# A change to a kernel

A Trainium2 kernel in raw Bass. Each change is traced through the code before it is run; then its result is given, and at the end why.

## The inputs

The reference program's inputs, by name, type and shape:

~~~text
L0_attn_x: float32 [8, 256, 128]
L0_attn_Wq: float32 [1024, 128]
L0_attn_Wk: float32 [1024, 128]
L0_attn_Wv: float32 [2048, 128]
L0_attn_Wb: float32 [16, 128]
L0_attn_Wa: float32 [16, 128]
L0_attn_A_log: float32 [16]
L0_attn_dt_bias: float32 [16]
L0_attn_Wo: float32 [128, 2048]
L0_attn_conv_q: float32 [1024, 4]
L0_attn_conv_k: float32 [1024, 4]
L0_attn_conv_v: float32 [2048, 4]
L0_ffn_weight: float32 [128, 128]
L1_attn_wq: float32 [128, 128]
L1_attn_wk: float32 [32, 128]
L1_attn_wv: float32 [32, 128]
L1_attn_wo: float32 [128, 128]
L1_ffn_Wr: float32 [8, 128]
L1_ffn_Wg: float32 [8, 512, 128]
L1_ffn_Wu: float32 [8, 512, 128]
L1_ffn_Wd: float32 [8, 128, 512]
~~~

## The kernel

This version passes the check below. Parts that the changes do not touch are left out, as marked.

~~~python
import concourse.bass as bass
from concourse import mybir
from contextlib import ExitStack
F32 = mybir.dt.float32
BF16 = mybir.dt.bfloat16
U32 = mybir.dt.uint32
ALU = mybir.AluOpType
ACT = mybir.ActivationFunctionType
AX = mybir.AxisListType
NB, T, D = 8, 256, 128
H, DK, DV = 16, 64, 128
NE, DFF = 8, 512
NP = NB // 2
NT = 16
GH = 2
NG = H // GH
NJ = GH * 4
NN = NP * NG
RK = 10
LAG = 9
# ... lines 21 to 27 stand in the diff
def program(nc, x_d, wqkv_d, conv_d, wab_d, gate_d, wo_d, sgn_d, lay2_d, wex_d,
            ident_d, bmask_d, emask_d, lmask_d, sel_d, reset_d, out_d):
    with ExitStack() as ctx:
        def sb(name, shape, dt=F32):
            return ctx.enter_context(nc.sbuf_tensor(name, shape, dt))
        def sem(name):
            return ctx.enter_context(nc.semaphore(name))
        D2 = [ctx.enter_context(nc.psum_tensor(f"pair{i}", [128, 1024], F32)) for i in range(2)]
        bank = [D2[i // 2][:, 512 * (i % 2):512 * (i % 2) + 512] for i in range(4)]
        bank += [ctx.enter_context(nc.psum_tensor(f"bank{i}", [128, 512], F32)) for i in range(4, 8)]
        X = sb("X", [128, NT, 128])
        ident = sb("ident", [128, 128])
# ... lines 40 to 62 left out
        YF = sb("YF", [128, NJ, 128])
        YP = sb("YP", [128, NJ, 64])
        XP = sb("XP", [128, NJ, 64])
        SU = sb("SU", [128, 512])
        su2 = SU[:, :].rearrange("p (r x t) -> p r x t", r=16, x=2)
        sub, tmp = su2[:, :, 0, :], su2[:, :, 1, :]
        diag = SU[:, 0:496:33]
# ... lines 70 to 74 left out
        idle = sb("idle", [128, 512], BF16)
        ones = sb("ones", [128, 32])
        spare = sb("spare", [128, 2])
        ST = sb("ST", [128, 8, 32])
# ... lines 79 to 96 stand in the diff
        RR = sb("RR", [128, 2, 4, GH])
# ... lines 98 to 105 stand in the diff
        tri = kyf[:, 520:584].rearrange("p (a b) -> p a b", a=8)
        first, full, order = kyf[:, 584:592], kyf[:, 592:600], kyf[:, 600:600 + NS]
        lane0 = kyf[:, 623:624]
# ... lines 109 to 111 left out
        PT = [[KQf[:, 4096 + 1024 * u:5120 + 1024 * u] for u in range(6)],
              [WQ[:, 1024 * u:1024 * u + 1024] for u in range(4)] + [AMf[:, 6144 + 1024 * u:7168 + 1024 * u] for u in range(2)]]
# ... lines 114 to 116 left out
        ONESM = flat(conv[:, :, :]).rearrange("p (m e) -> p m e", m=4)
        Qy, Q1, Q2 = kcf[:, 0:512], kcf[:, 512:768].bitcast(BF16), kcf[:, 768:1024].bitcast(BF16)
        Q3 = kyf[:, 624:880].bitcast(BF16)
        Ky = [KQf[0:32, 4096:4608]] + [vyf[0:32, 0:512]] * 3
        K1 = [a.bitcast(BF16) for a in [KQf[0:32, 4608:4864]] + [vyf[0:32, 512:768]] * 3]
        K2, K3 = emask[0:32, 0:256].bitcast(BF16), idle[0:32, 0:512]
        MX = [SM[:, 5632 + 32 * i:5664 + 32 * i].rearrange("p (x c g m) -> p x c g m", x=2, c=2, g=2) for i in range(2)]
        MY = [SM[:, 5696 + 16 * i:5712 + 16 * i] for i in range(2)]
        MXP = [[SM[:, o:o + 24].bitcast(BF16).rearrange("p (c k) -> p c k", c=2) for o in (5728 + 48 * i, 5752 + 48 * i)] for i in range(2)]
# ... lines 126 to 138 stand in the diff
        Ab = XPf[:, 384:416].bitcast(BF16).rearrange("p (t e) -> p t e", t=8)
        S1, W12 = XPf[:, 416:424], [XPf[:, 424 + 16 * i:440 + 16 * i].rearrange("p (k t) -> p k t", k=2) for i in range(2)]
# ... lines 141 to 143 left out
        CM2 = PPf[:, 72:256].rearrange("p (i e) -> p i e", i=NS)
        EID = PPf[:, 256:256 + NS]
        POS = [PPf[:, 280 + 16 * i:296 + 16 * i].bitcast(U32).rearrange("p (k t) -> p k t", k=2) for i in range(2)]
        IW = [PPf[:, 312 + NS * i:312 + NS * i + NS].bitcast(U32) for i in range(2)]
        (l_x, l_id, l_wq, l_cv, l_wab, l_gate, l_mask, l_wo) = (
            sem(f"l_{n}") for n in ("x", "id", "wq", "cv", "wab", "gate", "mask", "wo"))
        l_aw, l_zero, l_rep = sem("l_aw"), sem("l_zero"), [sem(f"l_rep{q}") for q in range(NP)]
        s_out = sem("s_out")
        s_set, s_zero, s_gexp = sem("s_set"), sem("s_zero"), sem("s_gexp")
        s_nst, s_nvar, s_nrs, s_nxn, s_ntr, s_nxT = (
            sem(f"s_n{n}") for n in ("st", "var", "rs", "xn", "tr", "xT"))
        s_kproj, s_kcopy, s_ktap, s_kfin, s_ksq, s_ksel = (
            sem(f"s_k{n}") for n in ("proj", "copy", "tap", "fin", "sq", "sel"))
        s_kconv, s_vconv = [sem("s_kconv0"), sem("s_kconv1")], [sem("s_vconv0"), sem("s_vconv1")]
        s_vproj, s_vcopy, s_vtap, s_vfin, s_vtr, s_vV = (
            sem(f"s_v{n}") for n in ("proj", "copy", "tap", "fin", "tr", "V"))
        s_gab, s_gd, s_ga, s_gn, s_gl, s_gs = (sem(f"s_g{n}") for n in ("ab", "d", "a", "n", "l", "s"))
        s_mk, s_gk, s_exp, s_am = (sem(f"s_{n}") for n in ("mk", "gk", "exp", "am"))
        s_fr, s_fw, s_gw, s_kt, s_nq, s_qp, s_qn = (sem(f"s_{n}") for n in ("fr", "fw", "gw", "kt", "nq", "qp", "qn"))
        s_fb, s_fd = [sem("s_fb0"), sem("s_fb1")], [sem(f"s_fd{i}") for i in range(3)]
        s_bi, s_su, s_i0, s_iy, s_ix, s_ia, s_ip, s_ib, s_ic, s_in, s_id, s_yfd, s_yfo, s_yfc = (
            sem(f"s_{n}") for n in ("bi", "su", "i0", "iy", "ix", "ia", "ip", "ib", "ic", "in", "id", "yfd", "yfo", "yfc"))
        s_bo = [sem(f"s_bo{a}") for a in range(4)]
        s_u1p, s_u1, s_v2p, s_v2, s_u2p, s_u2 = (sem(f"s_{n}") for n in ("u1p", "u1", "v2p", "v2", "u2p", "u2"))
        s_o, s_ot, s_ms, s_mt, s_r1, s_r2, s_wo, s_x = (
            sem(f"s_{n}") for n in ("o", "ot", "ms", "mt", "r1", "r2", "wo", "x"))
        s_sgn, s_sgp, s_sgx = sem("s_sgn"), sem("s_sgp"), sem("s_sgx")
        s_one = sem("s_one")
        s_pp, s_p1, s_py, s_p2, s_p3, s_vz = (sem(f"s_{n}") for n in ("pp", "p1", "py", "p2", "p3", "vz"))
        s_un, s_em = [sem("s_un0"), sem("s_un1")], [sem("s_em0"), sem("s_em1")]
        s_tp, s_cm, s_ct, s_cq, l_mx, s_sm, s_dc, s_eo, s_xa = (
            sem(n) for n in ("s_tp", "s_cm", "s_ct", "s_cq", "l_mx", "s_sm", "s_dc", "s_eo", "s_xa"))
# ... lines 176 to 182 stand in the diff
        def squares_of(t):
            return (et, vc)[t // 2 % 2][:, t % 2, :] if t < NK0 else kc[:, t % 2, :]
        def ky_of(t):
            return (ky, vy)[t // 2 % 2 if t < NK0 else 0][:, t % 2]
        def kc_of(t):
            return (kc, qb)[t // 2 % 2 if t < NK0 else 0][:, t % 2, :]
# ... lines 189 to 227 left out
        TB = (53, 76)
        TILE = [TB[i // NS] + i % NS for i in range(NTL)]
# ... lines 230 to 237 left out
        def at_tick(t, *items):
            SIDE.setdefault(t, []).extend(items)
# ... lines 240 to 260 left out
        for q, b, per in ((1, 2, 6), (2, 11, 3), (3, 27, 3)):
            for i in range(len(REP)):
                at_tick(b + i // per, ("rep", q, i))
        for p in range(NP):
            b = 12 * p + 23
            at_tick(b, ("stats", ("ex", p)))
            at_tick(b + 1, ("scale", ("ex", p)))
            at_tick(b + 2, ("norm", ("ex", p)))
            at_tick(b + 3, ("router", p))
        for S in range(2):
# ... lines 271 to 273 left out
            at_tick(b + 2, ("route", S, 2))
            at_tick(b + 3, ("route", S, 3))
# ... lines 276 to 284 stand in the diff
            at_tick(TILE[i], ("G", i))
        for i in range(NTL):
            at_tick(TILE[i] + 1, ("Y", i))
# ... lines 288 to 299 stand in the diff
            items = []
            for ch in range(2):
# ... lines 302 to 312 left out
            return items + SIDE.get(t, [])
# ... lines 314 to 356 left out
        NS_SET = 8
# ... lines 358 to 361 left out
        def _(e):
            e.dma_start(X[:, :, :], x_d.rearrange("b (c p) d -> p (b c) d", p=128)).then_inc(l_x, 16)
            e.dma_start(ident[:, :], ident_d).then_inc(l_id, 16)
# ... lines 365 to 386 left out
            def exponents(n):
# ... lines 388 to 391 left out
                for i in range(3):
# ... lines 393 to 404 left out
                    e.dma_start(ER[q % 5].rearrange("p (x t) -> p x t", t=w),
                                rows.unsqueeze(0).to_broadcast([128, 512 // w, w])).then_inc(s_fd[i], 16)
            def spread(n):
# ... lines 408 to 412 left out
                for hh in range(GH):
                    e.dma_start(FB[64 * hh:64 * hh + 64, sl, :],
                                fscr[p % 2, GH * g + hh:GH * g + hh + 1, :].to_broadcast([64, 512])).then_inc(s_fb[sl], 16)
            def blocks(n):
# ... lines 417 to 424 left out
                for a in range(4):
                    e.wait_ge(s_bo[a], 16 * n + 16)
                    rows = scratch[a].rearrange("(m c) r t -> m c (r t)", c=3)
                    for h in range(2):
                        e.dma_start(SU[32 * a + 8 * h:32 * a + 8 * h + 8, 0:496], rows[:, 0:2, 528 * h:528 * h + 496]).then_inc(s_bi, 16)
# ... lines 430 to 441 stand in the diff
                    if q == 0:
                        e.wait_ge(s_fw, 16 * NP)
                        e.wait_ge(s_gw, 16 * NP)
                        e.wait_ge(s_qp, NP)
                        e.wait_ge(s_one, 1)
                    elif q == 1:
                        e.wait_ge(s_am, 6 * NN)
                        e.wait_ge(s_gk, 3 * NN)
                        e.wait_ge(s_one, 3)
# ... lines 451 to 461 left out
            def item(kind, *a):
# ... lines 463 to 470 left out
                elif kind == "load":
                    i, = a
# ... lines 473 to 478 stand in the diff
                    e.dma_start(XSR[i % NX], xs_d[i // NS][128 * (i % NS):128 * (i % NS) + 128, :]).then_inc(l_xs[i % NX], 16)
                elif kind == "wgt":
                    i, = a
                    e.wait_ge(s_ix2, 2 * (i // NS) + 2)
                    if i >= 6:
                        e.wait_ge(s_y, i - 5)
                    else:
                        e.wait_ge(s_x, 8 * NN)
# ... lines 487 to 496 stand in the diff
                    e.dma_start(out_d[t // 2, (t % 2) * 128:(t % 2) * 128 + 128, :], X[:, t, :]).then_inc(s_out, 16)
            factors(0)
# ... lines 499 to 520 left out
        def _(e):
            def norm(key, b, sm, value):
                i = NI[key]
                e.wait_ge(s_nxn, i + 1)
                if sm is None:
                    second_bank(value)
                elif i != 1:
                    e.wait_ge(sm, value)
# ... lines 529 to 535 stand in the diff
                p = gap(s, "gates")
                if p is not None:
                    e.wait_ge(s_gd, 7 * p + 2)
                key = gap(s, "norm")
                if key is not None:
                    e.wait_ge(s_nxT, NI[key] + 1)
# ... lines 542 to 641 left out
            def half(a, lv, odd):
# ... lines 643 to 723 left out
            def out(n, hh):
# ... lines 725 to 734 left out
                for bt in range(2):
                    e.matmul(b[:, bt * 256:bt * 256 + 256], U[:, hh, 2 * bt, :], AM[:, hh, bt, 512:768],
                             start=True, stop=False, skip_group_check=True)
                    ins = e.matmul(b[:, bt * 256 + 128:bt * 256 + 256], U[:, hh, 2 * bt + 1, :], AM[:, hh, bt, 384:512],
                                   start=False, stop=True, skip_group_check=True)
# ... lines 740 to 746 stand in the diff
                ins.then_inc(s_ms, 1)
            def wout(n, hh):
# ... lines 749 to 779 left out
            for t in range(NK0):
# ... lines 781 to 789 left out
                if t == 2:
                    e.wait_ge(s_set, NS_SET - 1)
                    for o in (0, 32, 64):
                        e.matmul(bank[7][o:o + 32, :], identb[:, 0:32], idle[:, :], start=True, stop=True)
                    e.matmul(bank[4][:, :], identb[:, :], idle[:, :], start=True, stop=True)
# ... lines 795 to 801 left out
            def prep(kind, q):
                b = bank[bank_of((kind, q))]
# ... lines 804 to 810 stand in the diff
                    e.matmul(b[0:32, :], awk, x, start=True, stop=True).then_inc(s_pp, 1)
                else:
# ... lines 813 to 863 left out
            def values(kind, ch, q, c):
                if kind == "pv" and c == 0:
                    if q == 0 and ch == 0:
                        e.wait_ge(s_yfo, NN)
                        e.wait_ge(s_iy, 2 * NN)
                        e.wait_ge(s_one, 3)
# ... lines 870 to 890 left out
            def router(p):
                x = NORMS[NI["ex", p]][4]
# ... lines 893 to 897 left out
            def rank(S):
# ... lines 899 to 902 left out
                for t in range(8):
                    ins = e.matmul(b[:, t + 1:9, :], every, Ab[:, t:t + 1, :].to_broadcast([128, 8 - t, 8]), start=False, stop=t == 7,
                                   skip_group_check=True)
                ins.then_inc(s_rk, 1)
            def expert(kind, i):
                W = WR[i % 6]
# ... lines 909 to 915 stand in the diff
                        e.wait_ge(l_w[i % 6], 16 * (i // 6) + 16)
                    e.wait_ge(*free((kind, i)))
# ... lines 918 to 1012 left out
        def _(e):
            def norm(key):
# ... lines 1015 to 1018 left out
                return e.activation(home[:, 0:w * 128], b[:, 0:w * 128], ACT.Copy).then_inc(s_nxT, 1)
# ... lines 1020 to 1116 left out
            def u1(n):
# ... lines 1118 to 1120 left out
                e.activation(U[:, :, 0:4:2, :], bank[6][:, :].rearrange("p (h b n) -> p h b n", h=GH, b=2), ACT.Copy).then_inc(s_u1, 1)
            def u2(n):
                e.wait_ge(s_u2p, n + 1)
                e.activation(U[:, :, 1:4:2, :], bank[6][:, :].rearrange("p (h b n) -> p h b n", h=GH, b=2), ACT.Copy).then_inc(s_u2, 1)
            def ot(n, hh):
# ... lines 1126 to 1129 left out
                e.activation(OT(n)[:, hh, :], obank(n, hh)[:, :], ACT.Copy).then_inc(s_ot, 1)
            norm(("l0", 0))
            e.wait_ge(s_set, NS_SET - 1)
# ... lines 1133 to 1160 left out
            def item(kind, *a):
                if kind == "Q":
# ... lines 1163 to 1168 left out
                    e.activation(Q1, bank[bank_of((kind, q))][:, :], ACT.Copy).then_inc(s_p1, 1)
                elif kind == "QQ":
                    q, = a
                    e.wait_ge(s_py, 2 * q + 1)
                    e.activation(Q2, Qy, ACT.Copy).then_inc(s_p2, 1)
                elif kind == "K":
# ... lines 1175 to 1181 left out
                    e.activation(K1[q], bank[bank_of((kind, q))][0:32, :], ACT.Copy).then_inc(s_p1, 1)
                elif kind == "KK":
                    q, = a
                    e.wait_ge(s_py, 2 * q + 2)
                    e.activation(K2, Ky[q], ACT.Copy).then_inc(s_p2, 1)
                elif kind == "V":
                    q, = a
                    e.wait_ge(s_pp, 3 * q + 3)
                    e.wait_ge(s_one, 3 if q else 1)
# ... lines 1191 to 1197 left out
                elif kind == "turn":
# ... lines 1199 to 1202 left out
                    e.activation(MXT[ch][x], bank[7][0:24, 0:256], ACT.Copy).then_inc(s_cq, 1)
# ... lines 1204 to 1215 left out
                elif kind == "T":
                    i, = a
                    e.wait_ge(s_et, i + 1)
                    if i >= 2:
                        e.wait_ge(s_u, i - 1)
                    e.activation(XST[i % 2], bank[7][:, 0:128], ACT.Copy).then_inc(s_xt, 1)
# ... lines 1222 to 1225 left out
                        e.wait_ge(s_h, i - 1)
                    e.activation(RG[i % 2], bank[4][:, :], ACT.Relu).then_inc(s_rg, 1)
# ... lines 1228 to 1236 stand in the diff
                        item(*it)
            for s in range(LAG, NN + LAG + 3):
# ... lines 1239 to 1290 left out
        def _(e):
            def norm(key, part=0):
# ... lines 1293 to 1296 left out
                elif key[0] == "sg":
                    e.wait_ge(s_x, 8 * NG * (key[1] + 1))
                elif key[0] == "at":
                    e.wait_ge(s_sgx, key[1] + 1)
                elif key[0] == "ex":
                    e.wait_ge(s_xa, 2 * key[1] + 2)
                s = st[:, i % 2, :]
                st6, mv, rs = (s[:, o:o + k * 4].rearrange("p (k w) -> p k w", k=4) for o, k in ((0, 6), (24, 2), (32, 2)))
                if part < 2:
                    for k in range(w):
                        ins = e.bn_stats(st6[:, k, :], X[:, t0 + k, :])
# ... lines 1308 to 1315 left out
                e.tensor_scalar(rs[:, 0:w, 0], mv[:, 0:w, 1], 1e-5, None, ALU.add).then_inc(s_nvar, 1)
            def norm2(key):
                i = NI[key]
                _, _, t0, w, _ = NORMS[i]
                s = st[:, i % 2, :]
                mv, rs = (s[:, o:o + k * 4].rearrange("p (k w) -> p k w", k=4) for o, k in ((24, 2), (32, 2)))
                e.wait_ge(s_nrs, i + 1)
# ... lines 1323 to 1329 stand in the diff
                return kc_of(t).rearrange("p (b t) -> p b t", b=2)
            def v2(v):
                return vc[:, v % 2, :].rearrange("p (b t) -> p b t", b=2)
            def tap(c, y, ct, s_c, m, k):
                if k:
                    e.wait_ge(s_c, 3 * m + k)
                e.scalar_tensor_tensor(c, y[:, :, k:k + 256], conv[:, ct, k:k + 1], c, ALU.mult, ALU.add).then_inc(s_c, 1)
# ... lines 1337 to 1347 left out
            def gates1(p):
                e.wait_ge(s_gab, 2 * p + 2)
                b = bank[2]
                e.tensor_scalar(gx, b[0:80, :], gate[:, 1:2], None, ALU.add).then_inc(s_gd, 1)
                e.tensor_copy(gB, b[96:112, :]).then_inc(s_gd, 1)
            def gates2(p, k):
                d = 7 * p
                if k == 0:
                    e.wait_ge(s_ga, 6 * p + 6)
                    e.scalar_tensor_tensor(gl, gx, 0.0, gl, ALU.max, ALU.add).then_inc(s_gd, 1)
                elif k == 1:
                    e.wait_ge(s_gd, d + 3)
                    e.tensor_scalar(gl, gl, gate[:, 5:6], None, ALU.mult).then_inc(s_gd, 1)
                elif k == 2:
                    e.scalar_tensor_tensor(gE, gB, 0.0, gE, ALU.min, ALU.subtract).then_inc(s_gd, 1)
                elif k == 3:
                    e.wait_ge(s_gd, d + 4)
                    e.tensor_tensor_scan(gc, reset, gl, 0.0, ALU.mult, ALU.add).then_inc(s_gd, 1)
                else:
                    e.wait_ge(s_gd, d + 6)
                    e.tensor_scalar(gc[32:48, :], gE, 0.6931471805599453, None, ALU.add).then_inc(s_gd, 1)
            def lengths1(p):
# ... lines 1370 to 1374 left out
                e.tensor_scalar(nq, bank[7][64:80, :], 1e-12, 1e-6, ALU.max, ALU.mult).then_inc(s_nq, 1)
# ... lines 1376 to 1381 left out
            def lengths2(p):
                e.wait_ge(s_gl, p + 1)
                e.wait_ge(s_gd, 7 * p + 7)
                e.scalar_tensor_tensor(gn, gn, gate[:, 3:4], gc, ALU.mult, ALU.add).then_inc(s_gs, 1)
# ... lines 1386 to 1403 left out
            def inv_turn(n):
# ... lines 1405 to 1407 left out
                e.transpose(flat(PP[:, :, :]).rearrange("p (t m) -> p t m", t=16),
                            sub.rearrange("p r t -> p t r").unsqueeze(2).to_broadcast([128, 16, 2, 16])).then_inc(s_i0, 1)
            def inv_y0(n):
                e.wait_ge(s_i0, 3 * n + 1)
                e.tensor_tensor(Y0[:, :, :].rearrange("p j (c t) -> p j c t", c=2),
                                flat(PP[:, :, :]).rearrange("p (t m) -> p t m", t=16)[:, :, 0:16].rearrange("p t (c j) -> p j c t", c=2),
                                mask16.rearrange("p (c t) -> p c t", c=2).unsqueeze(1).to_broadcast([128, NJ, 2, 16]), ALU.mult).then_inc(s_i0, 1)
# ... lines 1415 to 1417 left out
            def inv_p0(n):
                e.wait_ge(s_ia, 2 * n + 1)
                e.tensor_scalar(PP0[:, :, 0:16], bank[4][:, 0:128].rearrange("p (j t) -> p j t", t=16), odd16, None, ALU.mult).then_inc(s_ip, 1)
# ... lines 1421 to 1424 left out
            def inv_w0(n):
# ... lines 1426 to 1429 left out
                e.tensor_tensor(YP[:, :, :].rearrange("p j (y t) -> p j y t", y=2), Y0[:, :, :].unsqueeze(2).to_broadcast([128, NJ, 2, 32]),
                                mask32.rearrange("p (y t) -> p y t", y=2).unsqueeze(1).to_broadcast([128, NJ, 2, 32]), ALU.mult).then_inc(s_i0, 1)
# ... lines 1432 to 1508 left out
            def top(ch, q, x):
# ... lines 1510 to 1516 left out
                e.scalar_tensor_tensor(my, mx, -1.0, part(0), ALU.mult, ALU.subtract).then_inc(s_tp, 1)
# ... lines 1518 to 1521 left out
            def route(S, k):
# ... lines 1523 to 1530 left out
                if k == 0:
                    e.wait_ge(s_lg, 2 * S + 2)
                    e.wait_ge(s_rd, then(e.tensor_reduce(S1, LG, AX.X, ALU.max)))
                    then(e.tensor_tensor(LG, LG, wide8(S1), ALU.subtract))
                elif k == 1:
                    e.wait_ge(s_re, S + 1)
                    e.wait_ge(s_rd, then(e.tensor_reduce(S1, SC, AX.X, ALU.add)))
                    e.wait_ge(s_rd, then(e.reciprocal(S1, S1)))
                    e.wait_ge(s_rd, then(e.tensor_tensor(SC, SC, wide8(S1), ALU.mult)))
                    e.wait_ge(s_rd, then(e.tensor_reduce(W12[S][:, 0, :], SC, AX.X, ALU.max)))
                    e.wait_ge(s_rd, then(e.tensor_tensor(EQ, SC, wide8(W12[S][:, 0, :]), ALU.is_equal)))
                elif k == 2:
                    e.wait_ge(s_rd, then(e.tensor_tensor(EQ, EQ, first.unsqueeze(1).to_broadcast([128, 8, 8]), ALU.mult)))
                    e.wait_ge(s_rd, then(e.tensor_reduce(S1, EQ, AX.X, ALU.max)))
                    e.wait_ge(s_rd, then(e.tensor_tensor(O1, EQ, wide8(S1), ALU.is_equal)))
                    e.wait_ge(s_rd, then(e.scalar_tensor_tensor(SC, O1, -2.0, SC, ALU.mult, ALU.add)))
                    e.wait_ge(s_rd, then(e.tensor_reduce(W12[S][:, 1, :], SC, AX.X, ALU.max)))
                elif k == 3:
                    e.wait_ge(s_rd, then(e.tensor_tensor(EQ, SC, wide8(W12[S][:, 1, :]), ALU.is_equal)))
                    e.wait_ge(s_rd, then(e.tensor_tensor(EQ, EQ, first.unsqueeze(1).to_broadcast([128, 8, 8]), ALU.mult)))
                    e.wait_ge(s_rd, then(e.tensor_reduce(S1, EQ, AX.X, ALU.max)))
                    e.wait_ge(s_rd, then(e.tensor_tensor(O2, EQ, wide8(S1), ALU.is_equal)))
                    then(e.tensor_tensor(Ab, O1, O2, ALU.add))
                elif k == 4:
                    e.wait_ge(s_rd, then(e.tensor_tensor(WS, W12[S][:, 0, :], W12[S][:, 1, :], ALU.add)))
                    e.wait_ge(s_rd, then(e.tensor_scalar(WS, WS, 1.1920928955078125e-07, None, ALU.add)))
                    e.wait_ge(s_rd, then(e.reciprocal(WS, WS)))
                    then(e.tensor_tensor(W12[S], W12[S], WS.unsqueeze(1).to_broadcast([128, 2, 8]), ALU.mult))
                elif k == 5:
# ... lines 1560 to 1562 left out
                    e.wait_ge(s_rd, then(e.tensor_tensor(CMP, wide8(RK9[:, 8, :]), full.unsqueeze(1).to_broadcast([128, 8, 8]), ALU.is_gt)))
                    e.wait_ge(s_rd, then(e.tensor_reduce(TL, CMP, AX.X, ALU.add)))
                    e.wait_ge(s_rd, then(e.tensor_tensor(CMP, TL.unsqueeze(1).to_broadcast([128, 8, 8]), tri, ALU.mult)))
                    e.wait_ge(s_rd, then(e.tensor_reduce(START, CMP, AX.X, ALU.add)))
                    then(e.tensor_tensor(END, START, TL, ALU.add))
                elif k == 6:
                    e.wait_ge(s_rd, then(e.scalar_tensor_tensor(RK9[:, 0:8, :], START.unsqueeze(1).to_broadcast([128, 8, 8]), 128.0, RK9[:, 0:8, :],
                                                                ALU.mult, ALU.add)))
                    then(e.tensor_tensor(EQ, RK9[:, 0:8, :], O1, ALU.mult))
                    e.wait_ge(s_rd, then(e.tensor_tensor(CMP, RK9[:, 0:8, :], O2, ALU.mult)))
                    then(e.tensor_reduce(POSf[:, 0, :], EQ, AX.X, ALU.add))
                    e.wait_ge(s_rd, then(e.tensor_reduce(POSf[:, 1, :], CMP, AX.X, ALU.add)))
                    e.tensor_copy(POS[S], POSf).then_inc(s_ix2, 1)
                else:
                    e.wait_ge(s_rd, then(e.tensor_tensor(CM2, END.unsqueeze(1).to_broadcast([128, NS, 8]),
                                                         order.unsqueeze(2).to_broadcast([128, NS, 8]), ALU.is_le)))
                    e.wait_ge(s_rd, then(e.tensor_reduce(EID, CM2, AX.X, ALU.add)))
                    e.wait_ge(s_rd, then(e.tensor_scalar(EID, EID, 7.0, 128.0, ALU.min, ALU.mult)))
                    e.tensor_scalar(IW[S], EID, lane0, None, ALU.add).then_inc(s_ix2, 1)
            def item(kind, *a):
# ... lines 1583 to 1594 left out
                elif kind == "max":
# ... lines 1596 to 1598 left out
                    if u == 0:
                        e.tensor_reduce(MX[ch][:, x, 0, :, :].rearrange("p g m -> p (g m)"), D2[ch][:, :].rearrange("p (a t) -> p a t", a=8),
                                        AX.X, ALU.max).then_inc(s_em[ch], 1)
                    else:
                        e.tensor_reduce(MX[ch][:, x, 1, :, 2 * u - 2:2 * u], D2[ch][:, :].rearrange("p (g m t) -> p g m t", g=2, m=2),
                                        AX.X, ALU.max).then_inc(s_em[ch], 1)
                    if u == 2:
                        top(ch, q, x)
                elif kind == "ctx":
# ... lines 1608 to 1613 left out
                    e.tensor_tensor(CT[ch], bank[5][:, 0:256], RC[ch], ALU.mult).then_inc(s_dc, 1)
                elif kind == "fin":
# ... lines 1616 to 1618 left out
                    e.tensor_tensor(X[:, t:t + 2, :], X[:, t:t + 2, :], bank[5][:, 0:256].rearrange("p (t n) -> p t n", t=2),
                                    ALU.add).then_inc(s_xa, 1)
                elif kind == "stats":
# ... lines 1622 to 1627 stand in the diff
                    p, = a
                    e.wait_ge(s_rp, p + 1)
# ... lines 1630 to 1633 left out
                elif kind == "U":
# ... lines 1635 to 1637 left out
                    if i >= 2:
                        e.wait_ge(s_y, i - 1)
                    e.tensor_tensor(HB[i % 2], bank[6][:, :], RG[i % 2], ALU.mult).then_inc(s_h, 1)
# ... lines 1641 to 1651 stand in the diff
                        item(*it)
            for s in range(LAG, NN + LAG + 3):
                g, i, j, w = s - LAG, s - LAG - 1, s - LAG - 2, s - LAG - 3
# ... lines 1655 to 1665 left out
                for it in PREP0.get(s - 1, []):
# ... lines 1667 to 1717 left out
        def _(e):
# ... lines 1719 to 1726 left out
            e.wait_ge(s_set, 2)
            norm(("l0", 0))
            e.wait_ge(s_set, NS_SET - 1)
            e.wait_ge(l_mask, 64)
            e.tensor_copy(emaskb[:, :, :], emask[:, :].rearrange("p (k t) -> p k t", k=2)).then_inc(s_zero, 1)
            e.memset(YF[:, :, :], 0.0).then_inc(s_zero, 1)
            e.memset(SU[:, :], 0.0).then_inc(s_zero, 1)
            e.memset(PP0[:, :, :], 0.0).then_inc(s_zero, 1)
            e.wait_ge(s_zero, 4)
            def substitute(n, late):
# ... lines 1737 to 1741 left out
                for k in range(14, 0, -1):
# ... lines 1743 to 1746 left out
                    e.tensor_tensor(tmp[:, 0:k, 0:15 - k], sub[:, 0:k, k:k + 1].to_broadcast([128, k, 15 - k]),
                                    sub[:, k:k + 1, k + 1:16].to_broadcast([128, k, 15 - k]), ALU.mult).then_inc(s_su, 1)
# ... lines 1749 to 1752 left out
            def scaled(n):
# ... lines 1754 to 1757 left out
                e.tensor_tensor(KT2[:, n % 2], KQ[:, n % RK, :, 0, :], FB[:, n % 2, :].rearrange("p (b t) -> p b t", b=2),
                                ALU.mult).then_inc(s_kt, 1)
# ... lines 1760 to 1765 left out
            def item(kind, *a):
# ... lines 1767 to 1772 left out
                elif kind == "KK":
                    q, = a
                    e.wait_ge(s_p2, 2 * q + 2)
                    if q == 0:
                        e.wait_ge(l_zero, 32)
                    e.tensor_tensor(K3, Ky[q], K2, ALU.subtract).then_inc(s_p3, 1)
# ... lines 1779 to 1805 stand in the diff
            for s in range(LAG, NN + LAG + 3):
                g, w = s - LAG, s - LAG - 3
# ... lines 1808 to 1815 left out
                if s == 34:
# ... lines 1817 to 1819 left out
                    e.memset(KQf[:, 2048:4096], 0.0).then_inc(s_one, 1)
                if s == 38: item("QQ", 0)
                if s == 39: item("KK", 0)
                if g == NN:
# ... lines 1824 to 1829 left out
                    e.memset(flat(conv[:, :, :]), 0.0).then_inc(s_one, 1)
                    e.wait_ge(s_one, 2)
                    for m in range(4):
                        ins = e.memset(ONESM[:, m, 8 * m:8 * m + 8], 1.0)
                    ins.then_inc(s_one, 1)
# ... lines 1835 to 1844 left out
def kernel(**inputs):
# ... lines 1846 to 1851 left out
    f4 = np.float32
# ... lines 1853 to 1888 left out
    def packed(a):
        return c((np.asarray(a, f4).view(np.uint32) >> 16).astype(np.uint16)).view(f4)
    full = lambda v: np.broadcast_to(np.asarray(v, f4).reshape(1, -1), (128, np.asarray(v).size))
    arrays["lay2"] = np.concatenate([
        i["L1_attn_wq"].reshape(2, 2, 4, 8, 128).transpose(1, 3, 0, 2, 4).reshape(128, 128).T,
        i["L1_attn_wk"].reshape(2, 2, 8, 128).transpose(1, 2, 0, 3).reshape(32, 128).T,
# ... lines 1895 to 1897 left out
        packed(c(np.where(s < t, f4(-1e30), f4(0)))),
        packed((s < t).astype(f4)),
        packed(np.ones((128, 128), f4)),
        full(e[None, :] < e[:, None]),
        full(8 - e),
# ... lines 1903 to 1908 stand in the diff
        i["L1_ffn_Wu"].transpose(0, 2, 1),
        i["L1_ffn_Wd"].transpose(0, 2, 1).reshape(8, 4, 128, 128).transpose(0, 2, 1, 3).reshape(8, 128, 512),
    ], axis=2).reshape(1024, 1536)
    order = ("x", "wqkv", "conv", "wab", "gate", "wo", "sgn", "lay2", "wex", "ident", "bmask", "emask", "lmask", "sel", "reset")
# ... lines 1913 to 1915 left out
    args = [nc.dram_tensor(k, v.shape, _mybir.dt.from_np(v.dtype), kind="ExternalInput").ap() for k, v in arrays.items()]
    out = nc.dram_tensor("out_0_dram", (NB, T, D), _mybir.dt.float32, kind="ExternalOutput").ap()
    program(nc, *args, out)
    res = _run(nc, [arrays], core_ids=[0])
    return res.results[0]["out_0_dram"]
~~~

## The check

Each version is built for the chip and then run in the instruction-level simulator with its race detector on. The run must end, and the outputs must be finite and agree with the reference within bounds. A version can fail by a data race, a semaphore race, a deadlock, NaN or inf, wrong values, a read of memory that it has not written, or a refusal by the build. The simulator fills memory that was never written with NaN and refuses most reads of bytes that still belong to an earlier tile.

## Change 1, to the kernel above

~~~diff
--- before.py
+++ after.py
@@ -21,7 +21,7 @@
 NS = 23
 NTL = 2 * NS
 LAY2 = 624
-NX = 8
+NX = 6
 def flat(a):
     names = "abcde"[:len(a.shape) - 1]
     return a.rearrange("p " + " ".join(names) + " -> p (" + " ".join(names) + ")")
@@ -79,18 +79,21 @@
         scratch = nc.dram_tensor("scratch", (4, 12, 32, 32), F32, kind="Internal").ap()
         fscr = nc.dram_tensor("fscr", (2, H, 512), F32, kind="Internal").ap()
         dscr = nc.dram_tensor("dscr", (2, H, 512), F32, kind="Internal").ap()
-        xs_d = [nc.dram_tensor(f"xs{i}", (NS * 128, 128), F32, kind="Internal").ap() for i in range(2)]
-        ys_d = [nc.dram_tensor(f"ys{i}", (NS * 128, 128), F32, kind="Internal").ap() for i in range(2)]
+        xs_d = [nc.dram_tensor(f"xs{i}", (NS * 128, 130), F32, kind="Internal").ap() for i in range(2)]
+        ys_d = [nc.dram_tensor(f"ys{i}", ((16 + NS) * 128, 128), F32, kind="Internal").ap() for i in range(2)]
         PP = sb("PP", [128, NJ, 64])
         QN = sb("QN", [128, 2, 4, H])
         Vt = sb("V", [128, 4, GH, 4, 128])
         U = sb("U", [128, GH, 4, 128])
         ky = sb("ky", [128, 2, 2, 259])
         vy = sb("vy", [128, 2, 2, 259])
-        kc = sb("kc", [128, 2, 512])
+        KC = sb("kc", [128, 1040])
+        kc = KC[:, 0:1024].rearrange("p (a t) -> p a t", a=2)
         vc = sb("vc", [128, 2, 512])
-        et = sb("et", [128, 2, 512])
-        qb = sb("qb", [128, 2, 512])
+        ET = sb("et", [128, 1040])
+        et = ET[:, 0:1024].rearrange("p (a t) -> p a t", a=2)
+        QB = sb("qb", [128, 1040])
+        qb = QB[:, 0:1024].rearrange("p (a t) -> p a t", a=2)
         xT = sb("xnT", [128, 3, 512])
         xn = sb("xn", [128, 4, 128])
         st = sb("st", [128, 2, 40])
@@ -98,8 +101,8 @@
         sgn = sb("sgn", [128, 128])
         ER = [SM[:, 0:512], SM[:, 512:1024], SM[:, 5632:6144], et[:, 0, :], et[:, 1, :]]
         KQf, AMf, Vf = flat(KQ[:, :, :, :, :]), flat(AMt[:, :, :, :, :]), flat(Vt[:, :, :, :, :])
-        YFf, kyf, vyf, etf, qbf = flat(YF[:, :, :]), flat(ky[:, :, :, :]), flat(vy[:, :, :, :]), flat(et[:, :, :]), flat(qb[:, :, :])
-        Uf, kcf, vcf = flat(U[:, :, :, :]), flat(kc[:, :, :]), flat(vc[:, :, :])
+        YFf, kyf, vyf, etf, qbf = flat(YF[:, :, :]), flat(ky[:, :, :, :]), flat(vy[:, :, :, :]), ET[:, :], QB[:, :]
+        Uf, kcf, vcf = flat(U[:, :, :, :]), KC[:, :], flat(vc[:, :, :])
         lay2 = kyf[:, 0:LAY2]
         awq, awk, awv, awo, wr = (kyf[:, o:o + k] for o, k in ((0, 128), (128, 32), (160, 32), (192, 128), (320, 8)))
         amaskT, below, every = (kyf[:, o:o + 64].bitcast(BF16) for o in (328, 392, 456))
@@ -126,13 +129,17 @@
         MXT = [[SM[0:24, o:o + 128].bitcast(BF16) for o in (5824 + 256 * i, 5952 + 256 * i)] for i in range(2)]
         RC = [Uf[:, 512 * i:512 * i + 256] for i in range(2)]
         CT = [Uf[:, 512 * i + 256:512 * i + 512] for i in range(2)]
+        PPf2 = flat(PP[:, :, :])[:, 376:376 + NX].bitcast(U32)
         XE = [a.rearrange("p (t n) -> p t n", t=8) for a in (etf, qbf)]
-        XSR = [kcf[:, 128 * k:128 * k + 128] for k in range(NX)]
+        XSR = [kcf[:, 130 * k:130 * k + 130] for k in range(NX)]
+        place = kyf[:, 880:888]
+        IDX = [PPf2[:, k:k + 1] for k in range(NX)]
         XST = [YFf[:, 384 + 128 * k:512 + 128 * k] for k in range(2)]
-        YB = [YFf[:, 640 + 128 * k:768 + 128 * k] for k in range(3)]
+        YB = [YFf[:, 640 + 128 * k:768 + 128 * k] for k in range(3)] + [SU[:, 128 * k:128 * k + 128] for k in range(3)]
+        NY = len(YB)
         RG = [vcf[:, 512 * k:512 * k + 512] for k in range(2)]
         HB = [vyf[:, 512 * k:512 * k + 512] for k in range(2)]
-        GB = [[Vf[:, 3072 + 256 * i + 128 * k:3072 + 256 * i + 128 * k + 128] for k in range(2)] for i in range(4)]
+        GB = [a.rearrange("p (t k n) -> p t k n", t=4, k=2) for a in (Vf[:, 3072:4096], AMf[:, 8192:9216])]
         WR = [AMf[:, 1536 * k:1536 * k + 1536] for k in range(4)] + [Vf[:, 1536 * k:1536 * k + 1536] for k in range(2)]
         XPf, PPf = flat(XP[:, :, :]), flat(PP[:, :, :])
         LG, SC, EQ, O1, O2, CMP = (XPf[:, o:o + 64].rearrange("p (t e) -> p t e", t=8) for o in (0, 64, 128, 192, 256, 320))
@@ -176,7 +183,8 @@
         RD, RD4 = 34, 17
         s_rp, s_lg, s_rd, s_re, s_rk, s_rkd, s_ix2 = (sem(f"s_{n}") for n in ("rp", "lg", "rd", "re", "rk", "rkd", "ix2"))
         l_sc, l_xs, l_w, l_ys, l_g = (sem("l_sc0"), sem("l_sc1")), [sem(f"l_xs{k}") for k in range(NX)], [sem(f"l_w{k}") for k in range(6)], [
-            sem(f"l_ys{k}") for k in range(3)], [sem(f"l_g{k}") for k in range(4)]
+            sem(f"l_ys{k}") for k in range(6)], [sem(f"l_g{k}") for k in range(2)]
+        s_place = sem("s_place")
         s_et, s_xt, s_g, s_u, s_rg, s_h, s_y, s_ye, s_xo = (sem(f"s_{n}") for n in ("et", "xt", "g", "u", "rg", "h", "y", "ye", "xo"))
         def ct_of(t):
             return (1 - t % 2) * 8 + (t // 2) % 8
@@ -276,9 +284,9 @@
             at_tick(b + 4, ("rank", S), ("route", S, 4), ("route", S, 5))
             at_tick(b + 5, ("route", S, 6))
             at_tick(b + 6, ("route", S, 7))
-            for h in range(8):
-                t = b + 5 + (2 * h // 3 if S else h)
-                at_tick(t, ("scat", S, h, t))
+            for m in range(16):
+                t = b + 5 + m // (3 if S else 2)
+                at_tick(t, ("scat", S, m, t))
         for i in range(NTL):
             at_tick(TILE[i] - 1, ("T", i))
         for i in range(NTL):
@@ -288,12 +296,14 @@
         for i in range(NTL):
             at_tick(TILE[i], ("U", i))
         for i in range(NTL):
-            at_tick(TILE[i] + 1, ("store", i))
+            at_tick(TILE[i], ("place", i))
+            at_tick({67: 70, 68: 73, 69: 73, 70: 73, 71: 73, 72: 73}.get(TILE[i] + 1, TILE[i] + 1), ("back", i))
             at_tick(max(TILE[i] - 6, TB[i // NS] - 2), ("load", i))
             at_tick(TILE[i - 6] + 2 if i >= 6 else TB[0] - 8 + i, ("wgt", i))
         for t in range(NT):
-            b = TB[1] + 3 + 2 * t if t < 8 else TILE[-1] + 2 + t - 8
-            at_tick(b, ("res", t))
+            b = TB[1] + 3 + 2 * t if t < 8 else TILE[-1] + 2
+            if t % 4 == 0:
+                at_tick(b, ("res", t // 4))
             at_tick(b + 2, ("add", t), ("out", t))
         NTICK = max(SIDE) + 1
         def tick(t):
@@ -430,12 +440,12 @@
             def weights():
                 e.wait_ge(s_kconv[0], 3 * NN)
                 e.wait_ge(s_kconv[1], 3 * NN)
-                e.dma_start(lay2, lay2_d).then_inc(l_aw, 16)
+                e.dma_start(lay2, lay2_d[:, 0:LAY2]).then_inc(l_aw, 16)
+                e.dma_start(place, lay2_d[:, LAY2:LAY2 + 8]).then_inc(l_aw, 16)
             def clear():
-                e.wait_ge(s_set, NS_SET - 1)
-                z = idle[:, 0:256].bitcast(F32)
                 for S in range(2):
-                    e.dma_start(xs_d[S].rearrange("(i p) c -> p i c", p=128), z.unsqueeze(1).to_broadcast([128, NS, 128])).then_inc(l_zero, 16)
+                    e.dma_start(xs_d[S].rearrange("(i p) c -> p i c", p=128),
+                                lay2_d[:, LAY2 + 8:].rearrange("p (i c) -> p i c", i=NS)).then_inc(l_zero, 16)
             def replicate(q, k):
                 side, jj, gp = REP[k]
                 if k == 0:
@@ -473,6 +483,7 @@
                     e.wait_ge(l_sc[i // NS], 256)
                     if i >= NX:
                         e.wait_ge(s_et, i - NX + 1)
+                        e.wait_ge(s_place, i - NX + 1)
                     else:
                         e.wait_ge(l_rep[3], 16 * len(REP))
                         e.wait_ge(s_p3, 2 * NP)
@@ -487,10 +498,16 @@
                     row = nc.values_load(IW[i // NS][0:1, i % NS:i % NS + 1], engines=[mybir.EngineType.SP], min_val=0, max_val=896,
                                          skip_runtime_bounds_check_because="the index is 128 times a count of at most 7")
                     e.dma_start(WR[i % 6], wex_d[bass.ds(row, 128), :]).then_inc(l_w[i % 6], 16)
-                elif kind == "store":
-                    i, = a
-                    e.wait_ge(s_ye, i + 1)
-                    e.dma_start(ys_d[i // NS][128 * (i % NS):128 * (i % NS) + 128, :], YB[i % 3]).then_inc(l_ys[i % 3], 16)
+                elif kind == "res":
+                    u, = a
+                    S, half = u // 2, u % 2
+                    for k in range(NY):
+                        e.wait_ge(l_ys[k], 16 * len([i for i in range(NS * (S + 1)) if i % NY == k]))
+                    if S:
+                        e.wait_ge(s_xo, 8 * half + 8)
+                    for k in range(2):
+                        r = 1024 * k + 512 * half
+                        e.dma_start(GB[half][:, :, k, :], ys_d[S][r:r + 512, :].rearrange("(t p) n -> p t n", p=128)).then_inc(l_g[half], 16)
                 elif kind == "out":
                     t, = a
                     e.wait_ge(s_xo, 2 * t + 2)
@@ -529,7 +546,7 @@
                 if i:
                     e.wait_ge(s_nxT, i)
                 for k in range(4):
-                    a = XE[key[1] // 2][:, 4 * (key[1] % 2) + k, :] if key[0] == "ex" else xn[:, k, :]
+                    a = XE[key[1] // 2][:, 4 * (key[1] % 2) + k, 0:128] if key[0] == "ex" else xn[:, k, :]
                     ins = e.transpose(b[:, k * 128:(k + 1) * 128], a, ident[:, :])
                 ins.then_inc(s_ntr, 1)
             def gap_wait(s):
@@ -740,7 +757,7 @@
                 ins.then_inc(s_o, 1)
             def squares(n):
                 e.wait_ge(s_ot, 2 * n + 2)
-                qv = flat(qb[:, :, :]).rearrange("p (x a i) -> p x a i", a=4, i=32)
+                qv = QB[:, 0:1024].rearrange("p (x a i) -> p x a i", a=4, i=32)
                 for a in range(4):
                     ins = e.matmul(bank[6][32 * a:32 * a + 32, 0:256].rearrange("p (x i) -> p x i", i=32), ones[:, :], qv[:, :, a, :],
                                    start=True, stop=True)
@@ -804,7 +821,7 @@
                 x = NORMS[NI["at", q]][4]
                 e.wait_ge(*free((kind, q)))
                 if kind == "Q":
-                    e.wait_ge(l_aw, 16)
+                    e.wait_ge(l_aw, 32)
                     e.wait_ge(s_nxT, NI["at", q] + 1)
                     e.matmul(b[:, :], awq, x, start=True, stop=True).then_inc(s_pp, 1)
                 elif kind == "K":
@@ -909,7 +926,7 @@
                 if kind == "T":
                     e.wait_ge(l_xs[i % NX], 16 * (i // NX) + 16)
                     e.wait_ge(*free(("T", i)))
-                    e.transpose(bank[7][:, 0:128], XSR[i % NX], ident[:, :]).then_inc(s_et, 1)
+                    e.transpose(bank[7][:, 0:128], XSR[i % NX][:, 0:128], ident[:, :]).then_inc(s_et, 1)
                 elif kind in ("G", "U"):
                     if kind == "G":
                         e.wait_ge(s_xt, i + 1)
@@ -1228,9 +1245,9 @@
                 elif kind == "Y":
                     i, = a
                     e.wait_ge(s_y, i + 1)
-                    if i >= 3:
-                        e.wait_ge(l_ys[i % 3], 16 * (i // 3))
-                    e.activation(YB[i % 3], bank[7][:, 0:128], ACT.Copy).then_inc(s_ye, 1)
+                    if i >= NY:
+                        e.wait_ge(l_ys[i % NY], 16 * (i // NY))
+                    e.activation(YB[i % NY], bank[7][:, 0:128], ACT.Copy).then_inc(s_ye, 1)
             def more(s, k):
                 for t in MORE.get((s, k), []):
                     for it in tick(t):
@@ -1323,7 +1340,7 @@
                 if i:
                     e.wait_ge(s_ntr, i)
                 for k in range(w):
-                    a = XE[key[1] // 2][:, 4 * (key[1] % 2) + k, :] if key[0] == "ex" else xn[:, k, :]
+                    a = XE[key[1] // 2][:, 4 * (key[1] % 2) + k, 0:128] if key[0] == "ex" else xn[:, k, :]
                     ins = e.tensor_scalar(a, X[:, t0 + k, :], mv[:, k, 0:1], rs[:, k, 0:1], ALU.subtract, ALU.mult)
                 ins.then_inc(s_nxn, 1)
             def k2(t):
@@ -1622,6 +1639,15 @@
                     norm(*a)
                 elif kind == "scale":
                     norm2(*a)
+                    key = a[0]
+                    if key[0] == "ex" and key[1] % 2 == 0:
+                        e.tensor_copy(XE[key[1] // 2][:, :, 128], place)
+                elif kind == "place":
+                    i, = a
+                    e.wait_ge(l_xs[i % NX], 16 * (i // NX) + 16)
+                    if i >= NX:
+                        e.wait_ge(l_ys[(i - NX) % NY], 16 * ((i - NX) // NY) + 16)
+                    e.tensor_scalar(IDX[i % NX], XSR[i % NX][:, 128:129], XSR[i % NX][:, 129:130], None, ALU.add).then_inc(s_place, 1)
                 elif kind == "signed":
                     signed(NP - 1, bank[4])
                 elif kind == "router":
@@ -1641,11 +1667,11 @@
                 elif kind == "add":
                     t, = a
                     S = t // 8
-                    e.wait_ge(l_g[t % 4], 32 * (t // 4) + 32)
+                    e.wait_ge(l_g[t // 4 % 2], 32 * S + 32)
                     for k in range(2):
                         if k:
                             e.wait_ge(s_xo, 2 * t + 1)
-                        e.scalar_tensor_tensor(X[:, t, :], GB[t % 4][k], W12[S][:, k, t % 8:t % 8 + 1], X[:, t, :], ALU.mult, ALU.add).then_inc(s_xo, 1)
+                        e.scalar_tensor_tensor(X[:, t, :], GB[t // 4 % 2][:, t % 4, k, :], W12[S][:, k, t % 8:t % 8 + 1], X[:, t, :], ALU.mult, ALU.add).then_inc(s_xo, 1)
             def more(s, k):
                 for t in MORE.get((s, k), []):
                     for it in tick(t):
@@ -1779,27 +1805,28 @@
                 elif kind == "stats":
                     norm(*a)
                 elif kind == "scat":
-                    S, h, t = a
+                    S, m, t = a
+                    h, k = m % 8, m // 8
                     e.wait_ge(s_ix2, 2 * S + 1)
                     if S:
                         e.wait_ge(s_et, t - TB[0] + 1)
                     else:
                         e.wait_ge(s_un[1], t - 6)
                     if h == 0:
-                        e.wait_ge(l_zero, 32)
-                    for k in range(2):
-                        e.indirect_dma_start(xs_d[S], bass.IndirectOffsetOnAxis(ap=POS[S][:, k, h:h + 1], axis=0), XE[S][:, h, :],
-                                             None).then_inc(l_sc[S], 16)
-                elif kind == "res":
-                    t, = a
-                    S = t // 8
-                    for k in range(3):
-                        e.wait_ge(l_ys[k], 16 * len([i for i in range(NS * (S + 1)) if i % 3 == k]))
-                    if t >= 4:
-                        e.wait_ge(s_xo, 2 * t - 6)
-                    for k in range(2):
-                        e.indirect_dma_start(GB[t % 4][k], None, ys_d[S], bass.IndirectOffsetOnAxis(ap=POS[S][:, k, t % 8:t % 8 + 1], axis=0)).then_inc(
-                            l_g[t % 4], 16)
+                        if k == 0:
+                            e.wait_ge(l_zero, 32)
+                        else:
+                            e.wait_ge(l_sc[S], 128)
+                        e.memset(XE[S][:, :, 129], 1024.0 * k).then_inc(s_one, 1)
+                        e.wait_ge(s_one, 2 * S + k + 4)
+                    e.indirect_dma_start(xs_d[S], bass.IndirectOffsetOnAxis(ap=POS[S][:, k, h:h + 1], axis=0), XE[S][:, h, :],
+                                         None).then_inc(l_sc[S], 16)
+                elif kind == "back":
+                    i, = a
+                    e.wait_ge(s_ye, i + 1)
+                    e.wait_ge(s_place, i + 1)
+                    e.indirect_dma_start(ys_d[i // NS], bass.IndirectOffsetOnAxis(ap=IDX[i % NX], axis=0), YB[i % NY], None).then_inc(
+                        l_ys[i % NY], 16)
             norm(("l0", 1))
             scaled(0)
             causal(0)
@@ -1903,6 +1930,8 @@
         full(128 * e),
         full(np.arange(23)),
         r[:, None].astype(f4),
+        (128 * e[None, :] + r[:, None]).astype(f4),
+        np.where(np.arange(130) == 128, (2048 + 128 * np.arange(NS)[None, :] + r[:, None])[:, :, None], 0).reshape(128, -1).astype(f4),
     ], axis=1).astype(f4)
     arrays["wex"] = np.concatenate([
         i["L1_ffn_Wg"].transpose(0, 2, 1),
~~~

### Trace

1. Hunks in order.
- `NX` goes from 8 to 6.
- `xs_d` rows widen to 130; `ys_d` grows to 39·128 rows; `KC`, `ET`, `QB` become [128,1040] with `kc`, `et`, `qb` as the first 1024 columns.
- `etf`, `qbf`, `kcf` now name the full 1040 columns.
- New `PPf2` (PP 376:382, U32), `place` (kyf 880:888), `IDX`; `XSR` slots of 130; `YB` gains three slots in `SU`; `GB` becomes two views, in `Vf` 3072:4096 and `AMf` 8192:9216.
- `l_ys` has 6 semaphores, `l_g` has 2; new `s_place`.
- Schedule: 16 "scat" per S; "place" at TILE[i]; "back" replaces "store"; "res" once per four t.
- `weights` adds a DMA into `place` on `l_aw`; `clear` reads `lay2_d` and loses its `s_set` wait.
- "load" waits on `s_place`; "res" moves to the sync queue as plain DMAs.
- PE: `XE[..., 0:128]`, `qv` from `QB`, `l_aw` 32, `XSR[:, 0:128]`.
- ACT "Y" uses `NY`.
- DVE: `norm2` slices 0:128; "scale" adds a copy into XE column 128; new "place"; "add" uses the new `GB`.
- Pool: "scat" split by k with a memset of column 129 on `s_one`; new "back".
- Host: two more blocks in `lay2`.

2. Shapes and space. 1040/8 = 130, so `XE` is [128,8,130]. `XSR` needs 6·130 = 780 ≤ 1040 columns. SBUF grows by 3·16·4 = 192 bytes per partition; the total cannot be formed. `lay2_d` gains 8 + 23·130 columns, matching `[:, LAY2:LAY2+8]` and `[:, LAY2+8:]` split with `i=NS`. `place` starts at 880, where `Q3` (624:880) ends, and ky holds 1036 columns. `PPf2` at 376:382 lies above `IW` (312:358) and inside PP's 512. `GB[1]` ends at 9216, past `PT`'s end at 8192; the size of AMt is left out. These close.

3. Values. A routed row carries column 128 = 128·h + r and column 129 = 1024·k, so IDX = 1024k + 128h + r. "res" reads rows 1024k + 512·half + 128t + p, which is token h = 4·half + t. Padding rows carry 2048 + 128i + r with column 129 zero, at most 4991 < 4992, unique in each DMA. The indices agree. The U32 output from `tensor_scalar` holds integers below 2^24.

4. `l_aw`. Two DMAs add 16 each, and PE waits for 32 before "Q", so both have landed for that reader. The DVE read of `place` at "scale" comes after the attention chain (`s_xa`), which descends from that PE wait, so it is ordered transitively.

5. The new write `e.tensor_copy(XE[key[1] // 2][:, :, 128], place)`. It carries no `then_inc`. In the DVE item it follows `norm2(*a)`, whose last `tensor_scalar` holds `ins.then_inc(s_nxn, 1)`, so `s_nxn` fires for an instruction issued before the copy and says nothing of it. With b = 12p + 23, it runs at tick 24 (p=0, S=0) and tick 48 (p=2, S=1). The reader is the scatter `indirect_dma_start(xs_d[S], ..., XE[S][:, h, :])`, which takes all 130 columns. Its waits: `s_ix2 ≥ 2S+1`, `s_un[1]` or `s_et`, `l_zero`, `l_sc`, `s_one`. Is the copy covered? `s_ix2` is raised by `tensor_copy(POS[S], POSf)` in route k=6, a later DVE instruction. The Trainium skill, "PSUM — Partial Sum Buffer", states that the VectorE queue is strict FIFO and that an increment on an engine instruction fires at its completion. Between the copy and that increment DVE runs "scale" for p=1 and a long chain of self-waits on `s_rd`. By that FIFO order the copy is done long before, which closes the read side, although no semaphore names this write itself.

6. The write side of the same copy. Column 128 of slot t is `etf` offset 130t + 128, for t = 0..7, spread over offsets 128 to 1038. For p=0, `norm2` writes slots 0..3 only (offsets below 520), but the copy also writes offsets 648, 778, 908 and 1038. Offsets 648 to 908 fall in `et[:, 1, :]`, which is `ER[4]`; offset 518 and slot 3's data (390:518) also cross from `et[:, 0]` into `et[:, 1]`. In the passing code p=0 touched only 0:512 at tick 24 and 512:1024 at tick 36. Are `et[:, 1]` and `qb[:, 1]` free at ticks 24 and 48? `ER[4]` is filled by `exponents(n)` and `qb` is read by `squares(n)`, both in the n < NN loop. The stats wait `s_xa ≥ 2p+2` follows attention of batch pair p, and some side ticks are run inside the `s` loop through `more`. The mapping `MORE` and the layer-0 users' last trips are left out, so the overlap is open but not shown by printed lines.

7. `s_one` counting. Before the change: memset at s == 34 gives 1, conv memset 2, ONESM 3. The scat memsets add 4, 5 (S=0), 6, 7 (S=1), matching `2S + k + 4`, provided they follow g == NN on Pool. All increments come from Pool, in order. Other waiters at 1 and 3 are met by the same increments as before.

8. The k=1 memset of column 129 overwrites bytes read by the eight k=0 scatters. `l_sc[S] ≥ 128` is waited first, and only those eight DMAs are issued by then, so 128 means all landed. "load" waits for 256, sixteen DMAs. The k=0 memset touches all slots, after `s_ix2`, hence after both norms. Closed.

9. `IDX` ring of 6. "place" i waits `l_ys[(i-6)%6] ≥ 16·((i-6)//6)+16`, the "back" of i-6. For i=6: `l_ys[0] ≥ 16`, back 0. ACT "Y" 6 waits the same, and back 6 waits `s_ye ≥ 7`, so one DMA per slot is in flight. "load" i waits `s_place ≥ i-5`, freeing `XSR`. All closed.

10. Delayed backs. TILE = 53..75, then 76..98. Back i sits at 54+i; ticks 67..72 are i = 13..18, moved to 70, 73, 73, 73, 73, 73. "place" 19 at tick 72 needs back 13 (70); place 20 at tick 73 needs back 14 (73), on Pool, which needs only Y 14 and place 14. Y 19 at tick 73 needs back 13. Scatters for S=1 wait `s_et ≥ t-52`, T issued at tick t-1 or before, whose load needs place i-6. No cycle appears; the route base b is left out.

11. "res" and `GB`. For S=0 it waits all backs of i < 23: counts 4,4,4,4,4,3. Res u=0 at tick 79, u=1 at 87. By then back 23 onward are in flight on these semaphores: back i at 54+i, so i = 23, 24, 25 by tick 79. Could `l_ys[0] ≥ 64` be met by a mix? Back 24 starts only after back 18 completes (step 9), so the count 64 belongs to back 18 alone. For S=1, `s_xo ≥ 8·half + 8` frees GB[half]: adds t=0..3 give 8, t=4..7 give 16. `l_g` waits 32S + 32 match two DMAs per res. `SU` slots in `YB`, and `AMf` 8192:9216, are reused long after their layer-0 users.

12. Weighing. Counts, indices and rings close. The riskiest new access is the unsignalled DVE copy into XE column 128: its read by the scatter is closed by `e.wait_ge(s_ix2, 2 * S + 1)` under DVE FIFO order, and its early reach into `et[:, 1]` depends on lines left out. No printed line shows a certain fault. A data race on that copy is the possible failure; a pass is the likelier forecast.

Verdict before the run: it passes the check (chance of passing: 57 in 100).

### Result

The version passed the check. It also gave the right result on a Trainium2 chip.

## Why change 1 passed

A near version failed with a data race:

~~~text
RaceCondition: Single-core race (core 0)
WRITE(ys0) without proper synchronization with prior op WRITE(ys0) that updates l_ys2 to 16, but this WRITE only waited on l_ys2 >= 0. Both are SDMA packets (numbered per (queue, engine) ring, over the whole run, in the order their producers registered them): prior is packets on SWDGE queue 0 (qPoolDynamic) engines 2,3,4,5,6,7,8,9,10,11,12,13,14,15 (#18 on engine 0); current is packets on SWDGE queue 0 (qPoolDynamic) engines 8,9,10,11,12,13,14,15 (#21 on engine 0): the two DMAs spray these bytes over their engines differently (or the simulator does not know which engine moves which byte of one [cut]
[cut]
~~~

From that version to this one:

~~~diff
--- before.py
+++ after.py
@@ -81,5 +81,5 @@
         dscr = nc.dram_tensor("dscr", (2, H, 512), F32, kind="Internal").ap()
         xs_d = [nc.dram_tensor(f"xs{i}", (NS * 128, 130), F32, kind="Internal").ap() for i in range(2)]
-        ys_d = [nc.dram_tensor(f"ys{i}", (17 * 128, 128), F32, kind="Internal").ap() for i in range(2)]
+        ys_d = [nc.dram_tensor(f"ys{i}", ((16 + NS) * 128, 128), F32, kind="Internal").ap() for i in range(2)]
         PP = sb("PP", [128, NJ, 64])
         QN = sb("QN", [128, 2, 4, H])
@@ -442,9 +442,9 @@
                 e.wait_ge(s_kconv[1], 3 * NN)
                 e.dma_start(lay2, lay2_d[:, 0:LAY2]).then_inc(l_aw, 16)
-                e.dma_start(place, lay2_d[:, LAY2 + 130:LAY2 + 138]).then_inc(l_aw, 16)
+                e.dma_start(place, lay2_d[:, LAY2:LAY2 + 8]).then_inc(l_aw, 16)
             def clear():
                 for S in range(2):
                     e.dma_start(xs_d[S].rearrange("(i p) c -> p i c", p=128),
-                                lay2_d[:, LAY2:LAY2 + 130].unsqueeze(1).to_broadcast([128, NS, 130])).then_inc(l_zero, 16)
+                                lay2_d[:, LAY2 + 8:].rearrange("p (i c) -> p i c", i=NS)).then_inc(l_zero, 16)
             def replicate(q, k):
                 side, jj, gp = REP[k]
@@ -1931,6 +1931,6 @@
         full(np.arange(23)),
         r[:, None].astype(f4),
-        full(np.where(np.arange(130) == 128, 2048, 0)),
         (128 * e[None, :] + r[:, None]).astype(f4),
+        np.where(np.arange(130) == 128, (2048 + 128 * np.arange(NS)[None, :] + r[:, None])[:, :, None], 0).reshape(128, -1).astype(f4),
     ], axis=1).astype(f4)
     arrays["wex"] = np.concatenate([
~~~

The weak place is the "back" scatter into `ys_d`. Six slots of `YB` allow several scatters in flight, and "back" waits only on `s_ye` and `s_place`. Scatters in different slots that are in flight together are unordered, so their destination rows must be disjoint.

In the near version `clear` broadcast `full(np.where(np.arange(130) == 128, 2048, 0))`, so every padding row of every tile carried index 2048. The message names a prior write to `ys0` that takes `l_ys2` to 16, which is back 2. The later write is likely back 5 (#21 against #18), and the shared bytes are likely row 2048.

The rule comes from the message: two DMA writes to the same bytes need proper synchronization, such as a wait on the first one's semaphore. The Trainium skill, "DMA: Bandwidth & Descriptors", agrees that a shared queue orders no writes, and it also requires unique indices within one scatter.

The passing version loads `2048 + 128 * np.arange(NS)[None, :] + r[:, None]` through `rearrange("p (i c) -> p i c", i=NS)`. Each padding row gets its own row, 2048 to 4991, inside `(16 + NS) * 128` = 4992. Routed rows use 1024k + 128h + r, below 2048, once each.

"res" reads only rows 0 to 2047, so the near version's clash likely harms no output on a chip (not run).

The trace in hindsight. Step 3 decided it: it derived 2048 + 128i + r and the bound 4991 < 4992. It claimed only "unique in each DMA", whereas the near version's race was between DMAs; the 128i term that closes it went unremarked, and step 12 ranked the copy into `XE` as riskiest.

One slip: step 6 says that in the passing code p=0 touched 512:1024 at tick 36. With `4 * (key[1] % 2) + k` and b = 12p + 23, that write is p=1's; p=0 touched only 0:512. Nothing later in the trace rests on it.

Steps 2 (size of `AMt`), 4, 6 (`MORE`), 7 (g == NN before the scatters), 10 (route base) and 11 (reuse of `SU` and `AMf`) rested on left-out lines. The pass settles them for the checker, including the unsignalled `tensor_copy` of steps 5 and 6 and the delayed backs; the chip run gave right values.

To carry over. When indirect scatters on different semaphores can be in flight together, check that destination rows are disjoint across the DMAs as well as within each, padding rows included; one shared dump row is an unordered write-after-write.
